# Rescheduling the feed-forward preparation of the last two batches into the first sixteen steps of the tile pipeline

A Trainium2 kernel in raw Bass, reviewed for correctness before it was run.

## The reference

~~~python
import numpy as np
import jax
import jax.numpy as jnp
def _softmax(x, axis=-1):
    return jax.nn.softmax(x, axis=axis)
def _gelu(x):
    return jax.nn.gelu(x, approximate=True)
def _silu(x):
    return jax.nn.silu(x)
def _sigmoid(x):
    return jax.nn.sigmoid(x)
def _layernorm(x, axis=-1, eps=1e-05):
    m = jnp.mean(x, axis=axis, keepdims=True)
    v = jnp.var(x, axis=axis, keepdims=True)
    return (x - m) / jnp.sqrt(v + eps)
def _scatter_add(tgt, idx, src, axis=0):
    return tgt.at[idx].add(src)
def _segment_sum(src, seg, n):
    return jax.ops.segment_sum(src, seg, n)
kernel_name = 'mk_flamingo_gated_d1_seqx_r2_4541a5'
def setup_inputs(seed: int=0):
    np.random.seed(seed)
    _w = jnp.asarray
    def _rec_inputs():
        import jax
        import jax.numpy as jnp
        _rk = jax.random.key(seed)
        x = 7.22e-05 + 1 * jax.random.normal(jax.random.fold_in(_rk, 1), (32, 224, 512), jnp.float32)
        _lenS = 224 - jax.random.randint(jax.random.fold_in(_rk, 7), (32,), 0, max(1, 224 // 4) + 1, jnp.int32)
        _lenS2 = 750 - jax.random.randint(jax.random.fold_in(_rk, 8), (32,), 0, max(1, 750 // 4) + 1, jnp.int32)
        _ctx_768P = jax.random.normal(jax.random.fold_in(_rk, 11), (32, 16, 384), jnp.float32)
        _ctx_768c = jax.random.dirichlet(jax.random.fold_in(_rk, 511), 0.3 * jnp.ones((16,), jnp.float32), (32, 750))
        _ctx_768t = jnp.einsum('bsk,bkd->bsd', _ctx_768c, _ctx_768P)
        _ctx_768t = _ctx_768t * jax.lax.rsqrt(jnp.mean(jnp.square(_ctx_768t)) + 1e-12) * 0.953939
        ctx_768 = 2.09791e-05 + 1.00001 * (_ctx_768t + 0.3 * jax.random.normal(jax.random.fold_in(_rk, 611), (32, 750, 384), jnp.float32))
        _validS = jnp.arange(224)[None, :] < _lenS[:, None]
        _validS2 = jnp.arange(750)[None, :] < _lenS2[:, None]
        _causal = jnp.tril(jnp.ones((224, 224), dtype=bool))
        mask_BxS_bk0 = jnp.logical_not(jnp.broadcast_to(_validS[:, :], (32, 224)))
        _g = jax.random.normal(jax.random.fold_in(_rk, 9001), (2, 1), jnp.float32)
        _g = jnp.sign(_g) * jnp.maximum(jnp.abs(_g), 1.0) + (_g == 0) * 1.0
        g_xattn = _g[0]
        g_ffn = _g[1]
        return (x, ctx_768, mask_BxS_bk0, g_xattn, g_ffn)
    x, ctx_768, mask_BxS_bk0, g_xattn, g_ffn = _rec_inputs()
    def _L0_xattn_setup():
        import jax, jax.numpy as jnp
        import numpy as np
        NUM_HEADS = 16
        key = jax.random.key(seed)
        k1, k2, k3, k4, k5 = jax.random.split(key, 5)
        B, N, C = (4, 1024, 512)
        N2, Cy = (512, 384)
        x = jax.random.normal(k1, (B, N, C), dtype=jnp.float32)
        y = jax.random.normal(k2, (B, N2, Cy), dtype=jnp.float32)
        pad_mask = jax.random.randint(k3, (B, N), 0, 2).astype(jnp.bool_)
        Wq = jax.random.normal(k4, (C, C), dtype=jnp.float32) * C ** (-0.5)
        Wkv = jax.random.normal(k5, (2 * C, Cy), dtype=jnp.float32) * Cy ** (-0.5)
        return {'x': x, 'y': y, 'pad_mask': pad_mask, 'Wq': Wq, 'Wkv': Wkv}
    _L0_xattn_all = _L0_xattn_setup()
    _L0_xattn_in = {k: v for k, v in _L0_xattn_all.items() if k in ('Wq', 'Wkv')}
    del _L0_xattn_all
    def _L0_ffn_setup():
        import jax, jax.numpy as jnp
        import numpy as np
        EPS = 1e-05
        def rmsnorm(x):
            return x * jax.lax.rsqrt(jnp.mean(x * x, axis=-1, keepdims=True) + EPS)
        def act_quant(x):
            scale = 127.0 / jnp.clip(jnp.max(jnp.abs(x), axis=-1, keepdims=True), 1e-05)
            q = jnp.clip(jnp.round(x * scale), -128.0, 127.0) / scale
            return x + jax.lax.stop_gradient(q - x)
        def weight_quant(w):
            scale = 1.0 / jnp.clip(jnp.mean(jnp.abs(w)), 1e-05)
            q = jnp.clip(jnp.round(w * scale), -1.0, 1.0) / scale
            return w + jax.lax.stop_gradient(q - w)
        def bitlinear(x, w, b):
            xq = act_quant(rmsnorm(x))
            wq = weight_quant(w)
            return jnp.einsum('bsd,fd->bsf', xq, wq) + b
        key = jax.random.key(seed)
        k0, k1, k2 = jax.random.split(key, 3)
        B, S, D, F = (2, 4096, 512, 2048)
        x = jax.random.normal(k0, (B, S, D), dtype=jnp.float32)
        w1 = jax.random.normal(k1, (F, D), dtype=jnp.float32) * (1.0 / np.sqrt(D))
        b1 = jnp.zeros((F,), dtype=jnp.float32)
        w2 = jax.random.normal(k2, (D, F), dtype=jnp.float32) * (1.0 / np.sqrt(F))
        b2 = jnp.zeros((D,), dtype=jnp.float32)
        return {'x': x, 'w1': w1, 'b1': b1, 'w2': w2, 'b2': b2}
    _L0_ffn_all = _L0_ffn_setup()
    _L0_ffn_in = {k: v for k, v in _L0_ffn_all.items() if k in ('w1', 'b1', 'w2', 'b2')}
    del _L0_ffn_all
    return {'x': x, 'ctx_768': ctx_768, 'mask_BxS_bk0': mask_BxS_bk0, 'g_xattn': g_xattn, 'g_ffn': g_ffn, 'L0_xattn_Wq': _L0_xattn_in['Wq'], 'L0_xattn_Wkv': _L0_xattn_in['Wkv'], 'L0_ffn_w1': _L0_ffn_in['w1'], 'L0_ffn_b1': _L0_ffn_in['b1'], 'L0_ffn_w2': _L0_ffn_in['w2'], 'L0_ffn_b2': _L0_ffn_in['b2']}
def reference(x, ctx_768, mask_BxS_bk0, g_xattn, g_ffn, L0_xattn_Wq, L0_xattn_Wkv, L0_ffn_w1, L0_ffn_b1, L0_ffn_w2, L0_ffn_b2):
    import jax
    import jax.numpy as jnp
    def _L0_xattn_ref(x, y, pad_mask, Wq, Wkv):
        import jax, jax.numpy as jnp
        import numpy as np
        NUM_HEADS = 16
        B, N, C = x.shape
        N2 = y.shape[1]
        H = NUM_HEADS
        d = C // H
        scale = d ** (-0.5)
        q = (x @ Wq.T).reshape(B, N, H, d).transpose(0, 2, 1, 3)
        kv = (y @ Wkv.T).reshape(B, N2, 2, H, d).transpose(2, 0, 3, 1, 4)
        k, v = (kv[0], kv[1])
        attn = jnp.einsum('bhnd,bhmd->bhnm', q * scale, k)
        attn = jnp.where(pad_mask[:, None, :, None], attn, jnp.float32(-1000000000.0))
        attn = jax.nn.softmax(attn, axis=-1)
        out = jnp.einsum('bhnm,bhmd->bhnd', attn, v)
        return out.transpose(0, 2, 1, 3).reshape(B, N, C)
    def _L0_ffn_ref(x, w1, b1, w2, b2):
        import jax, jax.numpy as jnp
        import numpy as np
        EPS = 1e-05
        def rmsnorm(x):
            return x * jax.lax.rsqrt(jnp.mean(x * x, axis=-1, keepdims=True) + EPS)
        def act_quant(x):
            scale = 127.0 / jnp.clip(jnp.max(jnp.abs(x), axis=-1, keepdims=True), 1e-05)
            q = jnp.clip(jnp.round(x * scale), -128.0, 127.0) / scale
            return x + jax.lax.stop_gradient(q - x)
        def weight_quant(w):
            scale = 1.0 / jnp.clip(jnp.mean(jnp.abs(w)), 1e-05)
            q = jnp.clip(jnp.round(w * scale), -1.0, 1.0) / scale
            return w + jax.lax.stop_gradient(q - w)
        def bitlinear(x, w, b):
            xq = act_quant(rmsnorm(x))
            wq = weight_quant(w)
            return jnp.einsum('bsd,fd->bsf', xq, wq) + b
        h = bitlinear(x, w1, b1)
        h = jax.nn.gelu(h, approximate=False)
        return bitlinear(h, w2, b2)
    x = x + jnp.tanh(g_xattn[0]) * _L0_xattn_ref(_layernorm(x, axis=-1), ctx_768, mask_BxS_bk0, L0_xattn_Wq, L0_xattn_Wkv)
    x = x + jnp.tanh(g_ffn[0]) * _L0_ffn_ref(_layernorm(x, axis=-1), L0_ffn_w1, L0_ffn_b1, L0_ffn_w2, L0_ffn_b2)
    return x
_drawn_inputs = setup_inputs
def setup_inputs(seed=0):
    import zlib
    import numpy as np
    out = dict(_drawn_inputs(seed))
    spreads = {'L0_ffn_b1': (0.0, 0.1), 'L0_ffn_b2': (0.0, 0.1)}
    factors = {}
    for name, (base, spread) in spreads.items():
        noise = np.random.default_rng([zlib.crc32(name.encode()), seed]).standard_normal(out[name].shape)
        drawn = base * np.exp(spread * noise) if base else spread * noise
        out[name] = jnp.asarray(drawn.astype(out[name].dtype))
    for name, factor in factors.items():
        out[name] = (out[name] * factor).astype(out[name].dtype)
    return out
~~~

## The kernel before

This version passed the check below.

Parts that the change does not touch are left out, as marked.

~~~python
from contextlib import ExitStack
import concourse.bass as bass
from concourse import mybir
F32, F32R = mybir.dt.float32, mybir.dt.float32r
BF16 = mybir.dt.bfloat16
I32, U8 = mybir.dt.int32, mybir.dt.uint8
I8 = mybir.dt.int8
ALU = mybir.AluOpType
ACT = mybir.ActivationFunctionType
AX = mybir.AxisListType
LN_EPS = 1e-5
RMS_EPS = 1e-5
CLIP = 1e-5
LEVELS = 127.0
ROUND = 12582912.0
def gated_cross_attention_bit_ffn(nc, x, ctx_t, mask_row, mask_col, g_xattn, g_ffn,
                                  wq_t, wkv_t, w1_t, b1, w2_t, b2, out):
    B, S, D = x.shape
    C, M = ctx_t.shape[1], ctx_t.shape[2]
    F = w1_t.shape[1]
    H = 16
    HD = D // H
    SCALE = HD ** -0.5
    DC, CC, FC = D // 128, C // 128, F // 128
    NBLK = 4
    R = S // NBLK
    HPG = 128 // HD
    NG = H // HPG
    NP = H // 2
    PW = 2 * HD
    RM = R + 1
    RP = 2 * RM
    MJ = 6
    MC = M // MJ
    MH = MJ // 2
    BANK = 512
    SEGS = ((0, BANK), (BANK, M))
    QTR = 8
    NQ = B // QTR
    ROWS = B * S
    NT = ROWS // 128
    PT = S // 2
    RING = 8
    FU = F // 2
    WP = F // 2
    KH = ((0, M // 2 + 1), (M // 2 + 1, M))
# ... lines 47 to 50 left out
    with outer:
        def sem(name):
            return outer.enter_context(nc.semaphore(name))
        def allocator(stack):
            return lambda name, shape, dt=F32: stack.enter_context(nc.sbuf_tensor(name, shape, dt))
        attn_d = nc.dram_tensor("attn_rows", [ROWS, D], F32, kind="Internal").ap()
        vmean_d = nc.dram_tensor("vmean_rows", [B, D], F32, kind="Internal").ap()
        x1_d = nc.dram_tensor("x1_rows", [ROWS, D + 1], F32, kind="Internal").ap()
        xq_d = nc.dram_tensor("xq_rows", [ROWS, D], I8, kind="Internal").ap()
        x1_s = nc.dram_tensor("x1_slow", [ROWS, D + 1], F32, kind="Internal").ap()
        xq_s = nc.dram_tensor("xq_slow", [ROWS, D], I8, kind="Internal").ap()
        x_flat = x.rearrange("b s d -> (b s) d")
        out_flat = out.rearrange("b s d -> (b s) d")
        psum = outer.enter_context(nc.psum_tensor("psum", [128, 8, BANK], F32))
# ... lines 65 to 164 left out
        TURN, LAG = 2, 3
# ... lines 166 to 176 left out
        EARLY = 2
        ENDS = [(B - 2 + i) * S // 128 for i in range(2)]
# ... lines 179 to 224 left out
        ONE = 1
        primed = (*main.primed(), *last.primed(), a_w, a_wuse, a_wsum, a_wmm, a_wmean, c_st, *aside.primed(), *rest.primed())
        RB = NBLK - 1
        class Slow:
            def __init__(self, eng, name):
                self.eng = eng
                self.n, self.most = eng.alloc_register("slow_" + name), eng.alloc_register("most_" + name)
                eng.reg_mov(self.n, 0)
                eng.wait_ge(a_flag, 5)
                eng.load(self.most, most[0:1, 0:1])
            def each(self, end, first, work, finish):
                with self.eng.If(self.eng.snap(self.most) > 1):
                    first()
                    with self.eng.Fori(0, end) as b:
                        f = self.eng.value_load(kind[0:1, bass.ds(b, 1)])
                        with self.eng.If(f > 1):
                            work(b, self.eng.snap(self.n))
                            self.eng.reg_add(self.n, self.n, 1)
                        with self.eng.Else():
                            self.eng.sem_inc(met_slow, 1)
                    finish(self.eng.snap(self.n))
                with self.eng.Else():
                    self.eng.sem_inc(met_slow, 1)
        def loop(eng, start, end, hint):
            return nc.Fori(start, end, engines=[eng.engine], hint_back_edge=hint)
        def batches(eng, period, middle, final, first=0, hint=False, peeled=0):
            period(-1, 1, -1, False)
            for b in range(2 * first):
                period(b, b, 0, False)
            with loop(eng, first, B // 4, hint) as t:
                for j in range(2):
                    period(eng.snap(2 * t + j), j, t, False)
            middle()
            for b in range(B // 2, B // 2 + 2 * peeled):
                period(b, b % 2, B // 4, True)
            with loop(eng, B // 4 + peeled, B // 2 - 1, hint) as t:
                for j in range(2):
                    period(eng.snap(2 * t + j), j, t, True)
            period(B - 2, 0, B // 2 - 1, True)
            final()
        def loads_ahead(b):
            return not isinstance(b, int) or b + 2 < B
        def projects_ahead(b):
            return not isinstance(b, int) or b + 1 < B
        def has_part(b):
            return not isinstance(b, int) or b >= 0
        def more_pairs(t, n):
            return not isinstance(t, int) or 2 * (t + n) < B
        def rows(t, b, k, n=1):
            return t[bass.ds(b * S + k * R, n * R), :]
        def one_row(t):
            return t.rearrange("(a n) -> a n", a=1)
        b_bias, b_b1 = sem("b_bias"), sem("b_b1")
        b_xq, b_x1 = [sem(f"b_xq{i}") for i in range(4)], [sem(f"b_x1{i}") for i in range(RING)]
        b_st = [sem(f"b_st{i}") for i in range(2)]
        t_xt, t_xe, t_h, t_he = sem("t_xt"), sem("t_xe"), sem("t_h"), sem("t_he")
        t_g, t_ss, t_hr, t_max, t_hs = sem("t_g"), sem("t_ss"), sem("t_hr"), sem("t_max"), sem("t_hs")
        t_hq, t_ht, t_hp = sem("t_hq"), sem("t_ht"), sem("t_hp")
        t_hd, t_hl = sem("t_hd"), sem("t_hl")
        t_y, t_ye, t_yo = sem("t_y"), sem("t_ye"), sem("t_yo")
        own_ms, own_h = sem("own_ms"), sem("own_h")
        def exists(k):
            return not isinstance(k, int) or 0 <= k < NT
        def is_step(s, n):
            return isinstance(s, int) and s == n
        def is_end(k):
            return isinstance(k, int) and k >= NT - LAG
        def is_early(s):
            return isinstance(s, int) and s < EARLY
        def run_steps(eng, step, first, end):
            for s in range(first, RING):
                step(s, s, 0)
            with eng.Fori(1, NT // RING - 1) as u:
                for j in range(RING):
                    step(eng.snap(u * RING + j), j, u)
            for s in range(NT - RING, end):
                step(s, s % RING, s // RING)
        def by_chunk(t):
            return t.rearrange("p (c r e) -> p c e r", r=128, e=4)
        def chunks(t):
            return t.rearrange("p (c e r) -> p c e r", r=128, e=4)
        def ring_at(j, u, lag, ring):
            return (j - lag) % ring, u * (RING // ring) + (j - lag) // ring + 1
        def ffn_sum(pool, h, x1_done, w):
            f_x, f_c, f_q, f_stats, f_mv, f_cols = sets[w]
            pool.tensor_tensor(f_x[:, h, 0:D], f_c[:, h, :], f_x[:, h, 0:D], ALU.add).then_inc(x1_done, 1)
        def ffn_moments(dve, h, own, mom_done, w):
            f_x, f_c, f_q, f_stats, f_mv, f_cols = sets[w]
            dve.bn_stats(f_stats[:, h, :], f_x[:, h, 0:D]).then_inc(own, 1)
            dve.wait_ge(own, 1)
            dve.bn_aggr(f_mv[:, h, :], f_stats[:, h, :]).then_inc(mom_done, 1)
# ... lines 316 to 348 left out
        with nc.Block() as block:
            @block.sync
            def _(sp):
# ... lines 352 to 371 left out
                def results(b):
# ... lines 373 to 375 left out
                    sp.dma_start(vmean_d[bass.ds(b, 1), :], attn[R:RM, :]).then_inc(last.st, 16)
                def ffn_load(q, b, whole, f=main, w=0):
                    f_x, f_c = sets[w][0:2]
                    if w == 1:
                        sp.wait_ge(f.x1, 2 * q)
                    for h in range(2):
# ... lines 382 to 389 left out
                        else:
# ... lines 391 to 394 left out
                            sp.dma_start(f_c[R:PT, 1, :], rows(attn_d, b, RB)).then_inc(f.ld[1], 16)
                def ffn_store(q, b, f=main, x1_to=x1_d, xq_to=xq_d, w=0):
                    f_x, f_q = sets[w][0], sets[w][2]
                    for h in range(2):
# ... lines 399 to 415 left out
                def slow(b, n):
                    sp.wait_ge(aside.yl, CC * n + ONE)
                    sp.sem_inc(met_sp, 1)
                    sp.dma_start(y[:], ctx_t[bass.ds(b, 1)].rearrange("a (c p) m -> p (a c) m", p=128)).then_inc(aside.y, 16)
                    with sp.Fori(0, NBLK) as k:
                        i = sp.snap(n * NBLK + k)
                        sp.wait_ge(rest.xt, i + ONE)
# ... lines 423 to 441 left out
                def step(s, j, u):
                    k = s + 2
                    if exists(k):
                        for i in range(2):
                            if is_step(k, ENDS[i]):
                                for h in range(2):
                                    sp.wait_ge(main.st[h], 32 * (B - 1 + i) + ONE)
                                copy_one(B - 2 + i, c_end[i])
                        slot, n = ring_at(j, u, -2, 4)
                        if exists(k - 4):
                            sp.wait_ge(t_xt, k - 4 + 1)
                            sp.sem_inc(met_sp, 1)
                        sp.dma_start(xq[:, slot, :], xq_d[bass.ds(k * 128, 128), :]).then_inc(b_xq[slot], 16)
                        slot, n = ring_at(j, u, -2, RING)
                        if exists(k - RING):
                            sp.wait_ge(t_yo, k - RING + 1)
                            sp.sem_inc(met_sp, 1)
                        sp.dma_start(x1[:, slot, :], x1_d[bass.ds(k * 128, 128), :]).then_inc(b_x1[slot], 16)
                    if is_step(s, 2):
                        stored(B - 1)
                        ffn_load(B - 1, B - 1, False, main, 1)
                    if is_step(s, NT - RING):
                        ffn_store(B - 2, B - 2)
                    if is_step(s, ENDS[0] - 2):
                        ffn_store(B - 1, B - 1, main, x1_d, xq_d, 1)
                    k = s - LAG - 2
                    if exists(k):
                        sp.wait_ge(t_yo, k + 1)
                        sp.sem_inc(met_sp, 1)
                        sp.dma_start(out_flat[bass.ds(k * 128, 128), :], yo[:, (j - LAG - 2) % 2, :]).then_inc(b_st[(j - LAG - 2) % 2], 16)
                def copies(b, done):
                    sp.dma_start(rows(x1_d, b, 0, NBLK), rows(x1_s, b, 0, NBLK)).then_inc(done, 16)
                    sp.dma_start(rows(xq_d, b, 0, NBLK), rows(xq_s, b, 0, NBLK)).then_inc(done, 16)
                def copies_first():
                    for h in range(2):
                        sp.wait_ge(main.st[h], 32 * (B - 2) + ONE)
                def copies_finish(n):
                    sp.wait_ge(c_st, n * 32 + ONE)
                    sp.sem_inc(met_sp, 1)
                def copy_one(b, done):
                    with sp.If(sp.snap(slow_sp.most) > 1):
                        f = sp.value_load(kind[0:1, b:b + 1])
                        with sp.If(f > 1):
                            copies(b, done)
                            sp.wait_ge(done, 32)
                        with sp.Else():
                            sp.sem_inc(met_slow, 1)
                    with sp.Else():
                        sp.sem_inc(met_slow, 1)
                ahead(-1, 1, -1)
# ... lines 492 to 500 left out
                for i in range(4):
                    whole = B // 8 if i < 3 else B // 8 - 2
                    with sp.Fori(1 if i == 0 else 0, whole) as u:
                        t = sp.snap(u + B // 8 * i)
                        for j in range(2):
# ... lines 506 to 521 left out
                copier.each(B - 2, copies_first, lambda b, n: copies(b, c_st), copies_finish)
                sp.wait_ge(main.k, 2 * NG * B + ONE)
                sp.wait_ge(main.v, MJ * B + ONE)
                sp.wait_ge(last.q, B // 2 + ONE)
                sp.wait_ge(a_yl, CC * B + ONE)
# ... lines 527 to 536 left out
                for i in range(2):
                    sp.wait_ge(b_st[i], 16 * (NT // 2))
            @block.gpsimd
            def _(pool):
# ... lines 541 to 549 left out
                pool.memset(minus[:], -1.0).then_inc(a_const, 1)
                def split_y(b, slot, f=main):
                    for c in range(CC):
                        pool.wait_ge(f.yh, CC * b + c + 1 + ONE)
# ... lines 554 to 568 left out
                pool.sem_clear(own_f)
                def summed(q, h, f=main, w=0):
                    pool.wait_ge(f.ld[h], (32, 48)[h] * (q + 1))
                    pool.sem_inc(met_pool, 1)
                    ffn_sum(pool, h, f.x1, w)
                def centred(q, h, f=main, w=0):
                    pool.wait_ge(f.mom, 2 * q + h + 1)
                    pool.sem_inc(met_pool, 1)
                    ffn_centre(pool, h, f.xc, f.x1b, 2 * q + h + 1, w)
                def rounded(q, h, f=main, w=0):
                    pool.wait_ge(f.max, 2 * q + h + 1)
                    pool.sem_inc(met_pool, 1)
# ... lines 581 to 597 left out
                def period(b, j, t, late):
                    ffn = not isinstance(b, int) or b >= 1
                    if j == 0 and more_pairs(t, 1):
                        rstd(last, t + 1)
                    if ffn:
                        for h in range(2):
                            summed(b - 1, h)
                        for h in range(2):
                            centred(b - 1, h)
# ... lines 607 to 615 left out
                def step(s, j, u):
                    k = s - 1
                    if exists(k):
                        c = cols[:, (j - 1) % RING, :]
                        pool.wait_ge(t_ss, k + 1)
                        pool.sem_inc(met_pool, 1)
                        pool.tensor_scalar(c[:, HMS:HMS + 1], c[:, HSS:HSS + 1], 1.0 / F, RMS_EPS, ALU.mult, ALU.add).then_inc(own_ms, 1)
                        pool.wait_ge(own_ms, 1)
                        pool.tensor_tensor(c[:, HR:HR + 1], c[:, HMS:HMS + 1], half[:], ALU.pow).then_inc(t_hr, 1)
                        pool.sem_clear(own_ms)
                    k = s - LAG - 1
                    if exists(k) and not is_end(k):
                        at_, slot = (j - LAG - 1) % 2, (j - LAG - 1) % RING
                        pool.wait_ge(t_ye, k + 1)
                        pool.sem_inc(met_pool, 1)
                        pool.tensor_tensor(yo[:, at_, :], yo[:, at_, :], x1[:, slot, 0:D], ALU.add).then_inc(t_yo, 1)
                    k = s - TURN
                    if exists(k) and not is_step(k, NT - 1):
                        for g in range(2):
                            pool.wait_ge(t_hp, 2 * k + g + 1)
                            if exists(k - 2):
                                pool.wait_ge(t_y, k - 1)
                            pool.sem_inc(met_pool, 1)
                            at_ = slice(FU * g, FU * g + FU)
                            pool.tensor_copy(chunks(hq_t[:, j % 2, at_]), by_chunk(hp_t[:, j % 2, FU // 4 * g:FU // 4 * g + FU // 4].bitcast(I8))).then_inc(t_hd, 1)
                    for h in range(2):
                        if is_step(s, 3 + h):
                            centred(B - 2, h)
                        if is_step(s, 5 + h):
                            rounded(B - 2, h)
                        if is_step(s, 6 + h):
                            centred(B - 1, h, main, 1)
                        if is_step(s, NT - RING + 1 + h):
                            rounded(B - 1, h, main, 1)
                    for h in range(2):
                        if is_step(s, 4):
                            summed(B - 1, h, main, 1)
                def final():
                    weights(B - 1)
                    for h in range(2):
                        summed(B - 2, h)
                    step(1, 1, 0)
                def slow(b, n):
                    split_y(n, 1, aside)
                    with pool.Fori(0, NBLK) as k:
                        rstd(rest, pool.snap(n * NBLK + k))
                    for part in (summed, centred, rounded):
                        for h in range(2):
                            part(n, h, aside)
                def slow_finish(n):
                    pool.wait_ge(s_done, 1)
                slow_pool = Slow(pool, "pool")
                slow_pool.each(B, lambda: None, slow, slow_finish)
                batches(pool, period, middle, final, 1)
                run_steps(pool, step, EARLY, NT + 1)
            @block.scalar
            def _(act):
                act.dma_start(mask_bytes, mask_row.rearrange("a (b s) -> (a b) s", s=S)).then_inc(a_mrow, 16)
                act.wait_ge(a_zero, 2)
                act.dma_start(xa[0:R, :], rows(x_flat, 0, RB)).then_inc(last.x, 16)
                act.dma_start(xa[RM:RM + R, :], rows(x_flat, 1, RB)).then_inc(last.x, 16)
                act.dma_start(mcol8[0:R, :], mask_col).then_inc(a_mask, 16)
                act.dma_start(mcol8[RM:RM + R, 0:(B - 1) * NBLK], mask_col[:, NBLK:]).then_inc(a_mask, 16)
                act.wait_ge(a_y, 16 + ONE)
                for c in range(CC):
                    act.activation(y_h[:, 0, c, :], y[:, c, :], ACT.Copy).then_inc(a_yh, 1)
                for i, arrived in ((1, a_wv), (0, a_wk)):
                    w = slice(D * i, D * i + D)
                    act.wait_ge(arrived, 16)
                    act.activation(wkv_h[:, :, w], wkv_raw[:, :, w], ACT.Copy).then_inc(a_whi, 1)
                act.wait_ge(a_wq, 16)
                act.activation(wq_s[:], wq_raw, ACT.Copy).then_inc(a_wqs, 1)
                act.wait_ge(a_gin, 32)
# ... lines 689 to 699 left out
                def next_y(b, j, c):
                    act.wait_ge(a_y, 16 * (b + 3) + ONE)
                    act.wait_ge(a_yfree, b + 1 + ONE)
                    act.activation(y_h[:, j, c, :], y[:, c, :], ACT.Copy).then_inc(a_yh, 1)
                def k_half(m, par, g, hf, f=main):
                    s0, s1 = KH[hf]
                    act.wait_ge(f.k, 2 * NG * m + (2 * g + hf + 1) + ONE)
                    act.activation(k_h[:, g, s0:s1], ps_proj[k_bank[par][g, hf]][:, 0:s1 - s0], ACT.Copy).then_inc(f.kh, 1)
                def v_chunk(m, par, slot, i, f=main):
                    act.wait_ge(f.v, MJ * m + i + 1 + ONE)
                    act.activation(v[:, slot, i, :], ps_proj[v_bank[par][i]][0:MC], ACT.Copy).then_inc(f.va, 1)
# ... lines 711 to 822 left out
                def squares(s, j):
# ... lines 824 to 826 left out
                    act.activation(squared[:], hid[:, j % 2, :], ACT.Square,
                                   accum_out=cols[:, j % RING, HSS:HSS + 1]).then_inc(t_ss, 1)
                def step(s, j, u):
                    if exists(s):
                        gelu(s, j, 0)
# ... lines 832 to 896 left out
            def _(dve):
# ... lines 898 to 937 left out
                def negated_max(p, n0, g, e):
                    i = 2 * g + e
                    dve.wait_ge(p.s, n0 + (i + 1))
                    dve.tensor_reduce(nmax[:, i:i + 1], ps_score[e][0:RP], AX.X, ALU.max, negate=True).then_inc(p.max, 1)
                def k_half(m, par, g, hf, f=main):
                    s0, s1 = KH[hf]
                    dve.wait_ge(f.kh, 2 * NG * m + (2 * g + hf + 1) + ONE)
                    dve.tensor_tensor(k_l[:, g, s0:s1], ps_proj[k_bank[par][g, hf]][:, 0:s1 - s0],
                                      k_h[:, g, s0:s1].bitcast(F32), ALU.subtract).then_inc(f.kl, 1)
                def v_chunk(m, par, slot, i, f=main):
                    dve.wait_ge(f.v, MJ * m + i + 1 + ONE)
                    dve.tensor_copy(v[:, slot, i, :], ps_proj[v_bank[par][i]][0:MC]).then_inc(f.vd, 1)
# ... lines 950 to 955 left out
                def divided(p, n, stored):
# ... lines 957 to 966 left out
                    dve.sem_clear(own_dve)
                def x1_moments(q, h, f=main, w=0):
                    dve.wait_ge(f.x1, 2 * q + h + 1)
                    ffn_moments(dve, h, own_dve, f.mom, w)
                def x1_peak(q, h, f=main, w=0):
                    dve.wait_ge(f.xc, 2 * q + h + 1)
                    ffn_peak(dve, h, f.max, w)
# ... lines 974 to 1101 left out
                def middle():
# ... lines 1103 to 1116 left out
                    dve.wait_ge(a_wmean, 7 + ONE)
                def widened(s, j, u, i):
                    slot, n = ring_at(j, u, 0, RING)
                    if i == 0:
                        dve.wait_ge(b_x1[slot], 16 * n)
# ... lines 1122 to 1125 left out
                    dve.scalar_tensor_tensor(out=hid[:, j % 2, at_], in0=ps_h_early if is_early(s) else ps_h[i],
                                             scalar=x1[:, slot, D:D + 1], in1=b1_row[:, at_],
                                             op0=ALU.mult, op1=ALU.add).then_inc(t_he, 1)
                def columns(s, j):
                    k = s - 1
                    if exists(k):
                        c = cols[:, (j - 1) % RING, :]
                        dve.wait_ge(t_hr, k + 1)
                        dve.wait_ge(t_max, k + 1)
# ... lines 1135 to 1139 left out
                        dve.wait_ge(own_h, 3)
                        dve.tensor_scalar(c[:, HS:HS + 1], c[:, HINV:HINV + 1], LEVELS, c[:, HR:HR + 1],
                                          ALU.mult, ALU.mult).then_inc(t_hs, 1)
                        dve.sem_clear(own_h)
                def inputs(k, j):
                    dve.wait_ge(t_xt, k + 1)
                    dve.tensor_copy(chunks(xq_t[:, j % 2, :]), by_chunk(ps_xb_early if is_early(k - 1) else ps_xb)).then_inc(t_xe, 1)
                def peak(s, j):
                    dve.wait_ge(t_g, 2 * s + 2)
                    dve.tensor_reduce(cols[:, j % RING, HMAX:HMAX + 1], hid[:, j % 2, :], AX.X, ALU.max,
                                      apply_absolute_value=True).then_inc(t_max, 1)
                def finished(k):
                    at_, c = k % 2, cols[:, k % RING, :]
                    dve.wait_ge(t_y, k + 1)
                    dve.wait_ge(t_yo, k)
                    dve.wait_ge(b_st[at_], 16 * (k // 2))
                    dve.scalar_tensor_tensor(out=yo[:, at_, :], in0=ps_y_end[k - (NT - LAG)], scalar=c[:, HDEQ:HDEQ + 1],
                                             in1=x1[:, k % RING, 0:D], op0=ALU.mult, op1=ALU.add).then_inc(t_yo, 1)
                def step(s, j, u):
                    if exists(s):
                        widened(s, j, u, 0)
                    if is_step(s, EARLY):
                        inputs(s + 1, j + 1)
                        widened(s, j, u, 1)
                    if exists(s) and not is_step(s, EARLY):
                        widened(s, j, u, 1)
                    columns(s, j)
                    k = s - TURN
                    if exists(k):
                        for g in range(2):
                            dve.wait_ge(t_ht, 2 * k + g + 1)
                            if is_step(k, NT - 1):
                                dve.wait_ge(t_y, k - 1)
                                dve.tensor_copy(chunks(hq_t[:, j % 2, FU * g:FU * g + FU]), by_chunk(ps_hb[g])).then_inc(t_hl, 1)
                                continue
                            if exists(k - 2):
                                dve.wait_ge(t_hd, 2 * (k - 2) + g + 1)
                            dve.tensor_copy(hp_t[:, j % 2, FU // 4 * g:FU // 4 * g + FU // 4], ps_hp[g]).then_inc(t_hp, 1)
                    if exists(s + 1) and not is_step(s, EARLY):
                        inputs(s + 1, j + 1)
                    if exists(s):
                        peak(s, j)
                    if isinstance(s, int) and s >= NT:
                        finished(NT - LAG + s - NT)
                    for h in range(2):
                        if is_step(s, 2 + h):
                            x1_moments(B - 2, h)
                        if is_step(s, 4 + h):
                            x1_peak(B - 2, h)
                        if is_step(s, 5 + h):
                            x1_moments(B - 1, h, main, 1)
                        if is_step(s, NT - RING + h):
                            x1_peak(B - 1, h, main, 1)
                def final():
                    b = B - 1
                    n0, n1 = b * NP + ONE, b * (2 * NP) + ONE
                    negated_max(last, n0, 0, 0)
                    negated_max(last, n0, 0, 1)
                    second_half(last, n1, 0, 0)
                    second_half(last, n1, 0, 1)
                    inputs(0, 0)
                    negated_max(last, n0, 1, 0)
                    negated_max(last, n0, 1, 1)
                    dve.wait_ge(b_bias, 16)
                    dve.tensor_scalar(b1_row[:], b1_row[:], bias_out[:], 1.0, ALU.mult, ALU.mult).then_inc(b_b1, 1)
                    heads_out(last, b, 0)
                    second_half(last, n1, 1, 0)
                    second_half(last, n1, 1, 1)
                    inputs(1, 1)
                    dve.wait_ge(b_b1, 1)
                    widened(0, 0, 0, 0)
                    negated_max(last, n0, 2, 0)
                    negated_max(last, n0, 2, 1)
                    heads_out(last, b, 1)
                    second_half(last, n1, 2, 0)
                    second_half(last, n1, 2, 1)
                    widened(0, 0, 0, 1)
                    negated_max(last, n0, 3, 0)
                    negated_max(last, n0, 3, 1)
                    heads_out(last, b, 2)
                    for e in range(2):
                        second_half(last, n1, 3, e)
                        dve.wait_ge(last.pt, n1 + (2 * (2 * 3 + e) + 1))
                        dve.tensor_copy(prob_t[:, 1, e, 0:MH, :].rearrange("p j n -> p (j n)"), ps_pt[e][0]).then_inc(last.pa, 1)
                    inputs(2, 2)
                    widened(1, 1, 0, 0)
                    heads_out(last, b, 3)
                    peak(0, 0)
                    columns(1, 1)
                    widened(1, 1, 0, 1)
                    divided(last, b, 32 * b + ONE)
                    peak(1, 1)
                def slow(b, n):
# ... lines 1233 to 1242 left out
                    k_half(n, 0, 3, 1, aside)
                    with dve.Fori(0, NBLK) as k:
                        i = dve.snap(n * NBLK + k)
                        n0, n1 = dve.snap(i * NP + ONE), dve.snap(i * (2 * NP) + ONE)
                        moments(rest, i, 16 * (i + 1) + ONE)
                        normalise(rest, i, b * NBLK + k)
                        heads(rest, i)
                        for g in range(NG):
                            for e in range(2):
                                negated_max(rest, n0, g, e)
                            for e in range(2):
                                second_half(rest, n1, g, e)
                            heads_out(rest, i, g)
                        divided(rest, i, 16 * i + ONE)
                    for part in (x1_moments, x1_peak):
                        for h in range(2):
                            part(n, h, aside)
                def slow_first():
                    dve.memset(xs, 0.0).then_inc(s_zero, 1)
                def slow_finish(n):
                    dve.wait_ge(s_done, 1)
                slow_dve.each(B, slow_first, slow, slow_finish)
                batches(dve, period, middle, final, 1)
                run_steps(dve, step, EARLY, NT + LAG)
            @block.tensor
            def _(pe):
                pe.wait_ge(a_const, 1)
                pe.wait_ge(a_flag, 3)
                pe.matmul(ps_kind, kind_b[:], ident[0:B, 0:B], start=True, stop=True).then_inc(a_live, 1)
                slow_pe = Slow(pe, "pe")
                def turn(p, n):
                    pe.wait_ge(p.xn, n + 1 + ONE)
                    pe.sem_inc(met_pe, 1)
                    for c in range(DC):
                        mm = pe.transpose(ps_xt[:, RP * c:RP * c + RP], p.buf[:, 128 * c:128 * c + 128], ident[0:RP, 0:RP])
                    mm.then_inc(p.xt, 1)
                def query(p, m):
                    pe.wait_ge(p.xe, m + 1 + ONE)
                    for g in range(NG):
                        for c in range(DC):
                            mm = pe.matmul(ps_q[:, g, :], wq_s[:, c, 128 * g:128 * g + 128], xn_t[:, RP * c:RP * c + RP],
                                           start=(c == 0), stop=(c == DC - 1))
                    mm.then_inc(p.q, 1)
                def scores(p, slot, g):
                    for n, (qs, ks) in enumerate(((q_h, k_h), (q_h, k_l), (q_l, k_h))):
                        for s0, s1 in SEGS:
                            for e in range(2):
                                r = slice(PW * e, PW * e + PW)
                                mm = pe.matmul(ps_score[e][0:RP, s0:s1], qs[r, slot, g, :, :].rearrange("p e r -> p (e r)"),
                                               ks[r, g, s0:s1], start=(n == 0), stop=(n == 2))
                                if n == 2 and s1 == M:
                                    mm.then_inc(p.s, 1)
                def k_half(par, slot, g, hf, chunks=range(CC), f=main):
                    s0, s1 = KH[hf]
                    w = slice(128 * g, 128 * g + 128)
                    out_ = ps_proj[k_bank[par][g, hf]][:, 0:s1 - s0]
                    for c in chunks:
                        for n, (ws, ys) in enumerate(((wkv_h, y_h), (wkv_h, y_l), (wkv_l, y_h))):
                            mm = pe.matmul(out_, ws[:, c, w], ys[:, slot, c, s0:s1],
                                           start=(c == 0 and n == 0), stop=(c == CC - 1 and n == 2))
                    if c == CC - 1:
                        mm.then_inc(f.k, 1)
                def v_chunk(par, slot, i, f=main):
                    mcols = slice(MC * i, MC * i + MC)
                    out_ = ps_proj[v_bank[par][i]][0:MC]
                    for c in range(CC):
                        for n, (ys, ws) in enumerate(((y_h, wkv_h), (y_h, wkv_l), (y_l, wkv_h))):
                            mm = pe.matmul(out_, ys[:, slot, c, mcols], ws[:, c, D:],
                                           start=(c == 0 and n == 0), stop=(c == CC - 1 and n == 2))
                    mm.then_inc(f.v, 1)
                def first_v_chunk():
                    out_ = ps_proj[v_bank[1][0]][0:MC]
                    pe.wait_ge(a_whi, 1)
                    for n, (ys, ws, ready, count) in enumerate(((y_h, wkv_h, a_yh, CC + ONE), (y_l, wkv_h, a_yl, CC + ONE), (y_h, wkv_l, a_wlo, 1))):
                        pe.wait_ge(ready, count)
                        for c in range(CC):
                            mm = pe.matmul(out_, ys[:, 0, c, 0:MC], ws[:, c, D:],
                                           start=(c == 0 and n == 0), stop=(c == CC - 1 and n == 2))
                    mm.then_inc(main.v, 1)
                def turn_prob(p, n0, g, e):
                    i = 2 * g + e
# ... lines 1324 to 1519 left out
                def period(b, j, t, late):
                    if j == 0:
                        even(b, isinstance(b, int) and b == B // 2)
                    else:
                        odd(b, t, has_part(b), projects_ahead(b))
                def widened(s, j, i):
                    if i == 0:
                        pe.wait_ge(t_xe, s + 1)
# ... lines 1528 to 1538 left out
                    mm.then_inc(t_h, 1)
                def inputs(k, j, u):
                    slot, n = ring_at(j, u, 0, 4)
                    pe.wait_ge(b_xq[slot], 16 * n)
# ... lines 1543 to 1548 left out
                def turned_back(s, j):
                    k = s - TURN
                    if exists(k):
                        pe.wait_ge(t_hq, k + 1)
                        for g in range(2):
# ... lines 1554 to 1558 left out
                            mm.then_inc(t_ht, 1)
                def step(s, j, u):
                    if is_end(s - LAG):
                        k = s - LAG
# ... lines 1563 to 1582 left out
                def narrowed(k, j):
                    if exists(k):
                        if is_end(k):
                            pe.wait_ge(t_he, 2 * NT)
                        elif exists(k - 1):
                            pe.wait_ge(t_ye, k)
# ... lines 1589 to 1707 left out
_LAUNCH = ("x", "ctx_t", "mask_row", "mask_col", "g_xattn", "g_ffn", "wq_t", "wkv_t", "w1_t", "b1", "w2_t", "b2")
def kernel(x, ctx_768, mask_BxS_bk0, g_xattn, g_ffn, L0_xattn_Wq, L0_xattn_Wkv,
# ... lines 1710 to 1724 left out
    for name in _LAUNCH:
        a = np.ascontiguousarray(laid_out[name])
        arrays["in_" + name] = a
        args.append(nc.dram_tensor("in_" + name, a.shape, mybir.dt.from_np(a.dtype), kind="ExternalInput").ap())
    out = nc.dram_tensor("out_rows", x.shape, F32, kind="ExternalOutput").ap()
# ... lines 1730 to 1733 left out
~~~

## The change

The moments, centring, peaks and rounding of the last two batches, and the sums of batch B-1, move out of crowded steps and into a staggered sequence over steps 4 to 14 on the Vector and GpSimd engines, one half batch per step. To make room, `run_steps` gains a `rings` argument, so these two engines unroll two rings in Python and loop over the rest. Batch B-1 is now rounded long before it is needed, so its store moves up beside that of batch B-2 at step `NT - RING`. The Vector step is also tidied by moving the packed-word copies into `words`.

~~~diff
--- before.py
+++ after.py
@@ -290,12 +290,12 @@
         def is_end(k):
             return isinstance(k, int) and k >= NT - LAG
         def is_early(s):
             return isinstance(s, int) and s < EARLY
-        def run_steps(eng, step, first, end):
-            for s in range(first, RING):
-                step(s, s, 0)
-            with eng.Fori(1, NT // RING - 1) as u:
+        def run_steps(eng, step, first, end, rings=1):
+            for s in range(first, rings * RING):
+                step(s, s % RING, s // RING)
+            with eng.Fori(rings, NT // RING - 1) as u:
                 for j in range(RING):
                     step(eng.snap(u * RING + j), j, u)
             for s in range(NT - RING, end):
                 step(s, s % RING, s // RING)
@@ -461,9 +461,8 @@
                         stored(B - 1)
                         ffn_load(B - 1, B - 1, False, main, 1)
                     if is_step(s, NT - RING):
                         ffn_store(B - 2, B - 2)
-                    if is_step(s, ENDS[0] - 2):
                         ffn_store(B - 1, B - 1, main, x1_d, xq_d, 1)
                     k = s - LAG - 2
                     if exists(k):
                         sp.wait_ge(t_yo, k + 1)
@@ -638,19 +637,18 @@
                             pool.sem_inc(met_pool, 1)
                             at_ = slice(FU * g, FU * g + FU)
                             pool.tensor_copy(chunks(hq_t[:, j % 2, at_]), by_chunk(hp_t[:, j % 2, FU // 4 * g:FU // 4 * g + FU // 4].bitcast(I8))).then_inc(t_hd, 1)
                     for h in range(2):
-                        if is_step(s, 3 + h):
+                        if is_step(s, 5 + h):
                             centred(B - 2, h)
-                        if is_step(s, 5 + h):
+                        if is_step(s, 7 + h):
                             rounded(B - 2, h)
-                        if is_step(s, 6 + h):
+                        if is_step(s, 9 + h):
+                            summed(B - 1, h, main, 1)
+                        if is_step(s, 11 + h):
                             centred(B - 1, h, main, 1)
-                        if is_step(s, NT - RING + 1 + h):
+                        if is_step(s, 13 + h):
                             rounded(B - 1, h, main, 1)
-                    for h in range(2):
-                        if is_step(s, 4):
-                            summed(B - 1, h, main, 1)
                 def final():
                     weights(B - 1)
                     for h in range(2):
                         summed(B - 2, h)
@@ -666,9 +664,9 @@
                     pool.wait_ge(s_done, 1)
                 slow_pool = Slow(pool, "pool")
                 slow_pool.each(B, lambda: None, slow, slow_finish)
                 batches(pool, period, middle, final, 1)
-                run_steps(pool, step, EARLY, NT + 1)
+                run_steps(pool, step, EARLY, NT + 1, 2)
             @block.scalar
             def _(act):
                 act.dma_start(mask_bytes, mask_row.rearrange("a (b s) -> (a b) s", s=S)).then_inc(a_mrow, 16)
                 act.wait_ge(a_zero, 2)
@@ -1154,17 +1152,9 @@
                     dve.wait_ge(t_yo, k)
                     dve.wait_ge(b_st[at_], 16 * (k // 2))
                     dve.scalar_tensor_tensor(out=yo[:, at_, :], in0=ps_y_end[k - (NT - LAG)], scalar=c[:, HDEQ:HDEQ + 1],
                                              in1=x1[:, k % RING, 0:D], op0=ALU.mult, op1=ALU.add).then_inc(t_yo, 1)
-                def step(s, j, u):
-                    if exists(s):
-                        widened(s, j, u, 0)
-                    if is_step(s, EARLY):
-                        inputs(s + 1, j + 1)
-                        widened(s, j, u, 1)
-                    if exists(s) and not is_step(s, EARLY):
-                        widened(s, j, u, 1)
-                    columns(s, j)
+                def words(s, j):
                     k = s - TURN
                     if exists(k):
                         for g in range(2):
                             dve.wait_ge(t_ht, 2 * k + g + 1)
@@ -1174,22 +1164,31 @@
                                 continue
                             if exists(k - 2):
                                 dve.wait_ge(t_hd, 2 * (k - 2) + g + 1)
                             dve.tensor_copy(hp_t[:, j % 2, FU // 4 * g:FU // 4 * g + FU // 4], ps_hp[g]).then_inc(t_hp, 1)
+                def step(s, j, u):
+                    if exists(s):
+                        widened(s, j, u, 0)
+                    if is_step(s, EARLY):
+                        inputs(s + 1, j + 1)
+                    if exists(s):
+                        widened(s, j, u, 1)
+                    columns(s, j)
+                    words(s, j)
                     if exists(s + 1) and not is_step(s, EARLY):
                         inputs(s + 1, j + 1)
                     if exists(s):
                         peak(s, j)
                     if isinstance(s, int) and s >= NT:
                         finished(NT - LAG + s - NT)
                     for h in range(2):
-                        if is_step(s, 2 + h):
+                        if is_step(s, 4 + h):
                             x1_moments(B - 2, h)
-                        if is_step(s, 4 + h):
+                        if is_step(s, 6 + h):
                             x1_peak(B - 2, h)
-                        if is_step(s, 5 + h):
+                        if is_step(s, 10 + h):
                             x1_moments(B - 1, h, main, 1)
-                        if is_step(s, NT - RING + h):
+                        if is_step(s, 12 + h):
                             x1_peak(B - 1, h, main, 1)
                 def final():
                     b = B - 1
                     n0, n1 = b * NP + ONE, b * (2 * NP) + ONE
@@ -1262,9 +1261,9 @@
                 def slow_finish(n):
                     dve.wait_ge(s_done, 1)
                 slow_dve.each(B, slow_first, slow, slow_finish)
                 batches(dve, period, middle, final, 1)
-                run_steps(dve, step, EARLY, NT + LAG)
+                run_steps(dve, step, EARLY, NT + LAG, 2)
             @block.tensor
             def _(pe):
                 pe.wait_ge(a_const, 1)
                 pe.wait_ge(a_flag, 3)
~~~

## The check

The check is the build for the chip, then a run in the instruction-level simulator with its race detector on. The run must end, and the outputs must be finite and agree with the reference within bounds. The ways it can end:

A. it passes
B. a data race: two accesses to the same memory (SBUF, PSUM or DRAM) that nothing orders, a PSUM bank conflict among them
C. a semaphore race: a wait that different increments can meet, or an increment or clear that is not ordered with a wait and can change what the wait sees
D. deadlock or hang: instructions wait on each other for ever, whether the build finds the cycle, the simulator stops, or the run times out
E. NaN or inf turns up in an output or on the way
F. wrong values: finite, but they differ from the reference by more than the check allows
G. a read of memory that was never written or still holds another tile's data, or an access out of bounds
H. the build refuses the kernel: no space, an operand or instruction that the hardware rules do not allow, or a check of the builder such as low-precision accumulation
I. the chip stops the program with an error

## The review, before the run

Constants: B = 32, S = 224, NT = 56, RING = 8, LAG = 3, EARLY = 2, `ENDS` = [52, 54], NT - RING = 48.

**Loop coverage: safe.** With `rings=2` the static part covers steps 2 to 15, `Fori(2, 6)` covers 16 to 47, and the tail starts at 48. For s = 8 to 15 the call is `step(s, s % RING, s // RING)`, so u = 1. `ring_at` then gives the same slot and count as the old loop trip, for example `b_x1[0]` at 32 for s = 8. SP shows no `rings` change, and `eng.Fori` is per engine. All moved Vector and GpSimd work lies at s ≤ 14, inside the unrolled part.

**Vector `step` rewrite: safe.** At s = 2 the order is still widened 0, inputs, widened 1. At other steps it is unchanged.

**Handshakes between Vector and GpSimd: safe.**
- B-2: moments at 4/5, centred at 5/6, peak at 6/7, rounded at 7/8.
- B-1: summed at 9/10, moments at 10/11, centred at 11/12, peak at 12/13, rounded at 13/14.
- Each stage but the first listed for its batch waits for the other engine's previous step. Increments on `x1`, `mom`, `xc` and `max` stay in (30,0), (30,1), (31,0), (31,1) order, so `2 * q + h + 1` names the right one.
- Mid-step waits form no cycle. Vector `columns(s)` needs the first part of GpSimd step s, and the GpSimd copy needs Vector `words(s)`.

**Working buffers: safe.** B-1 uses set 1. The two batches now overlap less than before, so any shared small tile is under less pressure. The loads remain at SP step 2 behind `sp.wait_ge(f.x1, 2 * q)`, which is 62 and is met by `summed(B - 2)` in `final`.

**Store semaphores: least trusted.** Both stores use `f=main`, so both raise `main.st[h]`. The wait targets step by 32 per batch and half, which fits an x1 store and an xq store of 16 each.

The old order was:
1. Step 48 issued the B-2 store.
2. Step 50 (k = 52 = `ENDS[0]`) ran `sp.wait_ge(main.st[h], 32 * (B - 1 + i) + ONE)`, which is 993.
3. Only later in step 50 did `if is_step(s, ENDS[0] - 2)` issue the B-1 store.
4. Step 52 waited for 1025.

So at most one batch of stores was in flight on each semaphore.

Now both stores are issued back to back at step 48. The B-1 rounding finished around step 14, so its compute waits do not hold it back. From a base of 961, four DMAs worth 64 increments are in flight on each `st[h]`, and the wait at step 50 asks for only 32 of them.

Those 32 can come from any mixture, for example the xq stores of both batches. The wait therefore no longer proves that batch 30 has landed. Being on the same SP queue does not help. The Trainium skill's page "DMA: Bandwidth & Descriptors" says that completion is not FIFO per issuing engine and asks for one semaphore per in-flight slot.

This wait protects the `x1_d` and `xq_d` reads of tile 52, rows 6656 to 6783, and batch 30 starts at row 6720. It also orders `copy_one(B - 2, ...)`, which may overwrite the same rows. A data race would follow, but the ambiguous wait comes first. The 1025 wait at step 52 is a full total and is sound.

The kernel avoids this pattern elsewhere: `b_xq` has four semaphores, `b_x1` has eight, `c_end` is separate per batch, and `ffn_load` has its `w == 1` guard. The body of `ffn_store` is not shown. A wait on `st` inside it for `w == 1` would close the hole. However, the old placement at exactly `ENDS[0] - 2`, directly behind the 993 wait, suggests that the order came from there.

**Numerics, shapes and space:** unchanged arithmetic and no new tiles.

Chances: A 19%, B 8%, C 66%, D 3%, E 0.5%, F 1%, G 1%, H 1%, I 0.5%.

Forecast: C.

## The result

The version failed with a semaphore race.

~~~text
SemaphoreRace: SP (I-1657) waits for semaphore $112 a_st0 >= 993, which can be met by SP (I-1627) (incremented it to 977), SP (I-1628) (incremented it to 993) and also by SP (I-1637) (incremented it to 1009), SP (I-1638) (incremented it to 1025): on hardware the wait may pass after either.
~~~

## The repair

A later version passed the same check. Against the failing version:

~~~diff
--- before.py
+++ after.py
@@ -456,18 +456,19 @@
                         if exists(k - RING):
                             sp.wait_ge(t_yo, k - RING + 1)
                             sp.sem_inc(met_sp, 1)
                         sp.dma_start(x1[:, slot, :], x1_d[bass.ds(k * 128, 128), :]).then_inc(b_x1[slot], 16)
                     if is_step(s, 2):
                         stored(B - 1)
                         ffn_load(B - 1, B - 1, False, main, 1)
                     if is_step(s, NT - RING):
                         ffn_store(B - 2, B - 2)
+                    if is_step(s, ENDS[0] - 2):
                         ffn_store(B - 1, B - 1, main, x1_d, xq_d, 1)
                     k = s - LAG - 2
                     if exists(k):
                         sp.wait_ge(t_yo, k + 1)
                         sp.sem_inc(met_sp, 1)
                         sp.dma_start(out_flat[bass.ds(k * 128, 128), :], yo[:, (j - LAG - 2) % 2, :]).then_inc(b_st[(j - LAG - 2) % 2], 16)
                 def copies(b, done):
                     sp.dma_start(rows(x1_d, b, 0, NBLK), rows(x1_s, b, 0, NBLK)).then_inc(done, 16)
                     sp.dma_start(rows(xq_d, b, 0, NBLK), rows(xq_s, b, 0, NBLK)).then_inc(done, 16)
~~~

## Why

**The fault.** The change removes the line `if is_step(s, ENDS[0] - 2):` from SP's `step`. The call `ffn_store(B - 1, B - 1, main, x1_d, xq_d, 1)` therefore joins `ffn_store(B - 2, B - 2)` under `if is_step(s, NT - RING):`, at step 48. Both calls work on `main`, so both raise `main.st[h]`.

The wait that suffers stands earlier in the text of `step` but runs two steps later:

`sp.wait_ge(main.st[h], 32 * (B - 1 + i) + ONE)`

It runs when k = s + 2 equals `ENDS[i]`. With B = 32, S = 224 and `ONE = 1`, `ENDS[0]` is 52, so at s = 50 the target is 32 * 31 + 1 = 993.

**The arithmetic.** The value before the two stores is 32 * 30 + 1 = 961. For h = 0 the message lists four increments of 16, all on SP:
- I-1627 and I-1628 raise the semaphore to 977 and 993.
- I-1637 and I-1638 raise it to 1009 and 1025.

By code order the first pair belongs to the store of batch 30 and the second to the store of batch 31. All four are issued before the wait I-1657, and no wait shown keeps the second pair behind the first. Any 32 of the 64 can lift 961 to 993, so passing the wait does not show that batch 30 has landed. That is what "on hardware the wait may pass after either" says.

Before the change, step 50 first executed the wait for 993 and only afterwards, lower in the same `step`, issued the store of batch 31. SP could not issue the second pair until the first had been counted in full. The later wait, at s = 52 for 1025, needs all 64 and has one meaning in either version.

**The repair.** It restores the single line `if is_step(s, ENDS[0] - 2):` and changes nothing else. Batch 31's store again follows the 993 wait on the same in-order engine. When that wait runs, only batch 30's increments are left to meet it. This cures the fault rather than silencing the check, because the later increments do not exist until the wait has passed.

**What is unrelated.** The `rings` argument, the staggered schedule of `summed`, `centred`, `rounded`, `x1_moments` and `x1_peak`, and the new function `words` all remain in the version that passed. Earlier rounding only made it look possible to store batch 31 sooner.

**What is not settled.** The body of `ffn_store` is left out above, so the kind of each store (x1 or xq) behind an instruction number cannot be read off. Whether the detector would also have reported a data race on `x1_d` or `xq_d` is not shown. A separate semaphore for batch 31's store would also keep its increments out of the 993 wait, but the 1025 wait would have to be adjusted (not run).

## On a chip

Yes, it could do harm: the Trainium skill's "DMA: Bandwidth & Descriptors" page says DMA completion is not FIFO per issuing engine and that two DMAs in flight on one semaphore can satisfy a wait meant for the first. By the code, SP could then load tile 52 (rows 6656 to 6783) from `x1_d` and `xq_d` before batch 30's rows, which begin at 6720, have landed. How often that would happen is not shown; the stores are issued two steps before the wait.

## The review in hindsight

The forecast was right, and so was the cause. The deciding step was to count what is in flight at the wait: "four DMAs worth 64 increments are in flight on each `st[h]`, and the wait at step 50 asks for only 32 of them." Comparing this with the old order, where the wait for 993 came before the second store in the same step, showed what the deleted condition had been doing. The message confirms the base of 961, the target of 993 and the end value of 1025.

The review also faced the one thing that could have closed the hole, a wait inside the unseen `ffn_store`, and weighed it by the old placement of the call. One sentence was tested only in part: "A data race would follow, but the ambiguous wait comes first." The message reports the ambiguous wait and says nothing about a data race.

## What to carry to other kernels

When a change issues a DMA earlier, list every wait on its semaphore that the DMA used to follow and now precedes. At each such wait, add up all DMA increments that can have been issued by then, from any engine; if they exceed the target and nothing else orders them, the wait no longer names one transfer, even when everything was issued by one engine in order. Keep the later DMA behind the wait or behind another that counts the earlier DMAs in full, give it its own semaphore, or wait for the full total. A condition that seems only to delay a call may be the ordering itself.
